# A change to a kernel

A Trainium2 kernel in raw Bass. Each change is traced through the code before it is run; then its result is given, and at the end why.

## The inputs

From the reference program:

~~~python
kernel_name = 'mk_flamingo_gated_d1_seqx_r4_59b707'
~~~

The reference program's inputs, by name, type and shape:

~~~text
x: float32 [4, 512, 256]
ctx_1024: float32 [4, 512, 256]
g_xattn: float32 [1]
g_ffn: float32 [1]
L0_xattn_wq: float32 [256, 256]
L0_xattn_bq: float32 [256]
L0_xattn_wk: float32 [256, 256]
L0_xattn_bk: float32 [256]
L0_xattn_wv: float32 [256, 256]
L0_xattn_bv: float32 [256]
L0_ffn_Wq: float32 [256, 256]
L0_ffn_Wk_c: float32 [256, 64]
L0_ffn_Wv_c: float32 [256, 64]
L0_ffn_Wk: float32 [64, 256]
L0_ffn_Wv: float32 [64, 256]
L0_ffn_Wo: float32 [256, 256]
L0_ffn_W_shared_in: float32 [256, 1024]
L0_ffn_W_shared_out: float32 [512, 256]
L0_ffn_W1_shared: float32 [256, 1024]
L0_ffn_W2_experts: float32 [8, 512, 256]
L0_ffn_Wg_gate: float32 [256, 2]
L0_ffn_We_gate: float32 [256, 8]
L0_ffn_group_bias: float32 [2]
L0_ffn_expert_bias: float32 [8]
L0_ffn_norm1_w: float32 [256]
L0_ffn_norm2_w: float32 [256]
~~~

## The kernel

This version passes the check below. Parts that the changes do not touch are left out, as marked.

~~~python
from contextlib import ExitStack
import numpy as np
import concourse.bass as bass
from concourse import mybir
F32 = mybir.dt.float32
BF16 = mybir.dt.bfloat16
I32 = mybir.dt.int32
U32 = mybir.dt.uint32
ALU = mybir.AluOpType
ACT = mybir.ActivationFunctionType
AX = mybir.AxisListType
P = 128
HG = 4
# ... lines 14 to 23 left out
def ge(eng, sem, value):
    if value > 0:
        eng.wait_ge(sem, value)
def flamingo_block(nc, x, ctx_in, g_xattn, g_ffn, wq, bq, wk, bk, wv, bv,
                   f_wq, f_wkc, f_wvc, f_wk, f_wv, f_wo, f_in, f_out, f_w1, f_w2,
                   f_gg, f_ge, f_gb, f_eb, n1, n2, rope, out):
    B, L, D = x.shape
    NH = 16
    DH = D // NH
    TT = L // P
    CT = D // P
    NG = NH // HG
# ... lines 36 to 47 left out
    STK = NTERM * DH
    KROWS = STK + MPART
    PAIRS = NH * TT // 2
    UNITS = NH * TT
    STEPS = UNITS // NG
    KTS = NG * TT
    SCR = [16 * 5, 16 * 3]
    SC = 1.0 / float(DH) ** 0.5
    VM = DH + 1
    assert (B, L, D, DH, CT, TT, DC, EPG) == (4, 512, 256, 16, 2, 4, 64, 4)
    INST = [("c", 0), ("c", 1), ("c", 2), ("c", 3), ("s", 0), ("s", 1), ("s", 2), ("s", 3)]
    NI = len(INST)
    GROUPS = NI * NG
    N_PAIRS = NI * PAIRS
# ... lines 62 to 78 stand in the diff
    def take_stage(stage, m):
        SLOTS.extend((stage, m, t) for t in range(len(OWNER[kind_of(stage, m)])))
    take_stage("proj", 0)
    take_stage("proj", 1)
    SLOTS.append(("turned", 0))
    for u_ in range(NI * UNITS):
        n_, g_, s_ = u_ // UNITS, u_ // STEPS % NG, u_ % STEPS
# ... lines 86 to 94 stand in the diff
        if key[0] in ("proj", "fa"):
            who = OWNER[kind_of(key[0], key[1])][key[2]]
            done[who] += 1
            FILLED[key] = len(FILLED) + 1
            EMPTIED[key] = (who, done[who])
    def slot_bank(key):
        return ps[:, SCORE_BANKS[SLOT[key] % 3], :]
# ... lines 102 to 105 left out
    for c_, lanes in enumerate(CLASSES):
        for lane in range(2):
            if c_ == 0 or CLASSES[c_ - 1][lane] != lanes[lane]:
                STARTS[lane].append(c_)
            RUN[lane].append(len(STARTS[lane]))
# ... lines 111 to 133 left out
        elif name_ in ("nets", "routed"):
# ... lines 135 to 139 left out
        elif name_ in ("totals", "places"):
# ... lines 141 to 155 left out
    with es:
        def sb(name, shape, dt):
            return es.enter_context(nc.sbuf_tensor(name, shape, dt))
        def sem(name):
            return es.enter_context(nc.semaphore(name))
# ... lines 161 to 164 left out
        fo = sb("fo", [P, CT, D], F32)
# ... lines 166 to 169 left out
        bv_bc = sb("bv_bc", [P, D], F32)
# ... lines 171 to 175 left out
        rope_sb = sb("rope_sb", [P, 2, L], F32)
# ... lines 177 to 179 left out
        before_ = sb("before", [P, P], F32)
# ... lines 181 to 187 left out
        src = [rows[:, i * TT:(i + 1) * TT, 0:D] for i in range(B)]
# ... lines 189 to 192 left out
        sa = [sas[:, i] for i in range(2)]
        nT = sb("nT", [P, CT, L], F32)
        cT = sb("cT", [P, CT, L], F32)
        qk = [sb(f"qk{i}", [P, 2, L], F32) for i in range(2)]
        hT = sb("hT", [P, HT, L], F32)
        rb = [hT[:, 2 * X:2 * X + 2, :] for X in range(2)]
        mix = sb("mix", [P, NPART * 2 * L + 2 * TT * NH * VM], F32)
        pp = mix[:, 0:NPART * 2 * L].bitcast(BF16).rearrange("p (x r o l) -> p x r o l", x=2, r=NPART, o=2)
        parts = [pp[:, i] for i in range(2)]
        vv = mix[:, NPART * 2 * L:].rearrange("p (n t h d) -> p n t h d", n=2, t=TT, h=NH)
        vp = [vv[:, i] for i in range(2)]
# ... lines 204 to 263 left out
        scrs = nc.dram_tensor("scrs", [NT * P, D], F32, kind="Internal").ap()
        s_w = sem("weights_loaded")
# ... lines 266 to 276 left out
        s_src = sem("normed_ready")
        s_tf = sem("stage_tile_full")
        s_tv = sem("stage_tile_emptied_by_dve")
        s_ta = sem("stage_tile_emptied_by_act")
        s_p0 = [sem(f"first_part_ready{i}") for i in range(2)]
# ... lines 282 to 287 stand in the diff
        s_x1 = sem("x1_ready")
        s_pool = sem("pool_chain")
        s_scr = [sem(f"scratch_written{i}") for i in range(2)]
        s_stk = [sem(f"stack_loaded{g}") for g in range(NG)]
        s_vp = sem("values_ready")
# ... lines 293 to 300 left out
        s_pv = sem("value_product")
        s_oc = sem("value_copied")
        s_sa = sem("self_attention_ready")
# ... lines 304 to 338 left out
        class Ring:
            n = 0
            def take(self):
                self.n += 1
                return self.n - 1, 2 + 2 * ((self.n - 1) % 2)
# ... lines 344 to 355 left out
        def _(sp):
# ... lines 357 to 361 left out
            for s_, d_ in ((src[0], wq), (src[1], wk), (sa[0], wv)):
                sp.dma_start(s_[:, 0:CT, :], d_.rearrange("(o p) c -> p o c", p=P)).then_inc(s_wn, 16)
# ... lines 364 to 375 left out
            for d_, s_ in small:
                sp.dma_start(d_, s_, allow_slow_non_contiguous=True).then_inc(s_ws, 16)
# ... lines 378 to 390 left out
            for d_, s_ in large:
                sp.dma_start(d_, s_).then_inc(s_w, 16)
            def next_ctx(b):
                m = INST.index(("c", b - 1))
                sp.wait_ge(s_ta, EMPTIED["proj", m, 3][1])
                load_ctx(b)
            next_ctx(1)
            def stack(n):
                par = n % 2
                for g in range(NG):
                    ge(sp, s_stk[g], (n - 1) * 64)
                def put(X, part, ready):
                    sp.wait_ge(ready[X], n + 1)
                    p_ = parts[X][:, part]
                    if X or Q_PART.count(part) == 1:
                        d_ = (scrk[par, part] if X else scrq[par, Q_PART.index(part)]).rearrange("(o p) t -> p o t", p=P)
                        sp.dma_start(d_, p_).then_inc(s_scr[X], 16)
                        return
                    r = Q_PART.index(part)
                    c = Q_PART.count(part)
                    for o in range(2):
                        d_ = scrq[par, r:r + c, o * P:(o + 1) * P].rearrange("r p t -> p r t")
                        sp.dma_start(d_, p_[:, o, :].unsqueeze(1).to_broadcast([P, c, L])).then_inc(s_scr[0], 16)
                for part, ready in enumerate((s_p0, s_p1, s_spl)):
                    put(0, part, ready)
                    put(1, part, ready)
                for X in range(2):
                    sp.wait_ge(s_scr[X], (n + 1) * SCR[X])
                for g in range(NG):
                    ge(sp, s_sT, ((n - 1) * NG + g + 1) * STEPS)
                    h_ = slice(g * HG, (g + 1) * HG)
                    def heads(scr, terms):
                        return scr[par, 0:terms].rearrange("r (d h) t -> (r d) h t", h=NH)[:, h_]
                    sp.dma_start(qs[0:STK, g], heads(scrq, NTERM)).then_inc(s_stk[g], 16)
                    row = 0
                    for terms in range(NPART, 0, -1):
                        sp.dma_start(ks[row:row + terms * DH, g], heads(scrk, terms)).then_inc(s_stk[g], 16)
                        row += terms * DH
            late = [
                (fin[:, 0], f_in.rearrange("(k p) n -> p k n", p=P)),
                (fin[:, 1], f_w1.rearrange("(k p) n -> p k n", p=P)),
                (fout[:], f_out.rearrange("(k p) n -> p k n", p=P)),
# ... lines 433 to 449 stand in the diff
            def tiles_of(scr, b):
                return scr[b * TT * P:(b + 1) * TT * P].rearrange("(t p) c -> p t c", p=P)
            sp.wait_ge(s_scf, 16 * NT)
            for b in range(B):
                sp.dma_start(srows[:, b * TT:(b + 1) * TT, :], tiles_of(scrf, b)).then_inc(s_srt[b], 16)
# ... lines 455 to 459 left out
            for b in range(B):
                sp.dma_start(src[b], tiles_of(scrs, b)).then_inc(s_ssh, 16)
        @block.gpsimd
        def _(pool):
            k = [0]
            def link(ins):
                k[0] += 1
                ins.then_inc(s_pool, 1)
                pool.wait_ge(s_pool, k[0])
# ... lines 469 to 475 left out
            def row_scale(b, kind):
# ... lines 477 to 480 left out
                pool.wait_ge(s_bst[kind], b + 1)
                pool.tensor_tensor(mdif[:], st[:, :, 1], st[:, :, 4], ALU.subtract)
                pool.tensor_tensor(mean[:], st[:, :, 1], st[:, :, 4], ALU.add)
                link(pool.tensor_tensor(nvar[:], st[:, :, 2], st[:, :, 5], ALU.add))
                pool.tensor_tensor(mdif[:], mdif[:], mdif[:], ALU.mult)
                pool.tensor_scalar(mean[:], mean[:], -0.5, None, ALU.mult)
                link(pool.tensor_scalar(nvar[:], nvar[:], 1.0 / D, 1e-5 if layer else 1e-6, ALU.mult, ALU.add))
                link(pool.tensor_scalar(mdif[:], mdif[:], 0.25, None, ALU.mult))
                link(pool.tensor_tensor(nvar[:], nvar[:], mdif[:], ALU.add))
                if not layer:
                    link(pool.tensor_tensor(mdif[:], mean[:], mean[:], ALU.mult))
                    link(pool.tensor_tensor(nvar[:], nvar[:], mdif[:], ALU.add))
                link(pool.tensor_tensor(sc, nvar[:], mhalf[:], ALU.pow))
                if layer:
                    link(pool.tensor_tensor(shift_[:, 2 * e + b % 2], mean[:], sc, ALU.mult))
                pool.sem_inc(s_ny[kind], 1)
            def split(n):
                pool.wait_ge(s_p0[0], n + 1)
                link(pool.tensor_tensor(qk[0][:], qk[0][:], parts[0][:, 0], ALU.subtract))
                pool.sem_inc(s_r0[0], 1)
                for X in range(2):
# ... lines 502 to 507 stand in the diff
                heads = sa[b % 2][:, :, g * HG * DH:(g + 1) * HG * DH]
                heads_done[0] += 1
                pool.wait_ge(s_hd, heads_done[0])
                link(pool.tensor_scalar(heads, heads, tg[:, 0:1], None, ALU.mult))
                link(pool.tensor_tensor(xs, xs, heads, ALU.add))
                if g == NG - 1:
                    pool.sem_inc(s_x1, 1)
            def stats(m):
                kind, b = INST[m]
                row_scale(b, "x" if kind == "c" else "x1")
            def constants():
                cells = NT * NCLS
                half = cells // 2
# ... lines 521 to 526 left out
                for i in range(2):
                    pool.affine_select(out=upto[:, i, 0:cells], in_=upto[:, i, 0:cells], compare_op=ALU.is_gt, fill=0.0,
                                       base=-half * i, pattern=[[1, cells]], channel_multiplier=-1).then_inc(s_cst, 1)
                    pool.affine_select(out=upto[:, i, cells:], in_=upto[:, i, cells:], compare_op=ALU.is_gt, fill=0.0,
                                       base=-half * i, pattern=[[NT, NCLS]], channel_multiplier=-1).then_inc(s_cst, 1)
# ... lines 532 to 548 left out
            stats(0)
            stats(1)
            pool.memset(stacks[96:P, 1], 1.0).then_inc(s_one, 1)
            pool.wait_ge(s_one, 1)
            split(1)
            constants()
            for n in range(NI):
                for g in range(NG):
                    gi = n * NG + g
# ... lines 558 to 569 stand in the diff
                pool.indirect_dma_start(dst[:], bass.IndirectOffsetOnAxis(ap=place[:, tile:tile + 1], axis=0), source, None).then_inc(done, 16)
            pool.wait_ge(s_plc, 1)
            for t in range(NT):
                spread(scrf, t, rows[:, t, :], s_scf)
            for b in range(B):
# ... lines 575 to 581 left out
            def result_scale(t):
                pool.wait_ge(s_ss, t + 1)
                link(pool.tensor_scalar(rs[:, t:t + 1], ssq[:, t:t + 1], 1.0 / D, 1e-6, ALU.mult, ALU.add))
# ... lines 585 to 600 left out
        def _(act):
            act.wait_ge(s_ws, 16 * N_SMALL)
            nc.scalar.activation(tg[:], gates[:], ACT.Tanh).then_inc(s_tg, 1)
            def copy_values(gi):
                act.wait_ge(s_pv, TT * (gi + 1))
                if gi:
                    act.wait_ge(s_rf, turned[gi - 1])
                nc.scalar.activation(oT[:], ps[:, 6, :], ACT.Copy).then_inc(s_oc, 1)
            def max_turned(gi):
                act.wait_ge(s_mtf, gi + 1)
                ge(act, s_mrow, (gi - 1) * 16 * MPART)
                nc.scalar.activation(mTs[:, gi % 2, :], slot_bank(("turned", gi))[:, 0:L // 2].bitcast(BF16)[0:MPART * HG, :],
                                     ACT.Copy).then_inc(s_mts, 1)
            def max_rows(gi):
                act.wait_ge(s_mts, gi + 1)
                for t in range(MPART):
                    act.dma_start(qs[STK + t:STK + t + 1, gi % NG, :, :],
                                  mTs[t * HG:(t + 1) * HG, gi % 2, :]).then_inc(s_mrow, 16)
            def normalise(m, half):
                kind, b = INST[m]
                norm = "x" if kind == "c" else "x1"
                e = 2 * NORMS.index(norm) + b % 2
                act.wait_ge(s_ny[norm], b + 1)
                for tt in (2 * half, 2 * half + 1):
                    last = nc.scalar.activation(src[b][:, tt, :], xin[b][:, tt, :], ACT.Identity,
                                                bias=shift_[:, e, tt:tt + 1], scale=scale_[:, e, tt:tt + 1])
                last.then_inc(s_src, 1)
# ... lines 628 to 635 stand in the diff
                act.wait_ge(s_r0[X], m + 1)
                nc.scalar.activation(parts[X][:, 1], qk[X][:], ACT.Copy).then_inc(s_p1[X], 1)
            def cross_tile(m, t):
                key = ("proj", m, t)
                if t < 2 * CT:
                    nc.scalar.activation((nT, cT)[t // CT][:, t % CT, :], full(key), ACT.Copy).then_inc(s_ta, 1)
                elif t < 8:
                    X, o = divmod(t - 4, 2)
# ... lines 644 to 651 stand in the diff
                    nc.scalar.activation(nT[:, t, :], full(key), ACT.Copy).then_inc(s_ta, 1)
                elif t == 4:
                    nc.scalar.activation(cT[:, 0, :], full(key), ACT.Copy).then_inc(s_ta, 1)
                elif t >= 7:
                    if t == 7:
                        act.wait_ge(s_pv, (m - 1) * KTS)
                    h = t - 7
                    v = full(key).rearrange("p (t h d) -> p t h d", t=2, h=NH)
                    nc.scalar.activation(vp[m % 2][:, 2 * h:2 * h + 2, :, 0:DH], v, ACT.Copy).then_inc(s_ta, 1)
                    if t == 8:
# ... lines 662 to 675 stand in the diff
                normalise(m, 1)
                project(m)
            second_part(1, 1)
            max_turned(0)
            max_rows(0)
            for n in range(NI):
                for g in range(NG):
                    gi = n * NG + g
                    for s in range(STEPS):
                        u = gi * STEPS + s
                        kt = gi * TT + s // HG
                        act.wait_ge(s_sT, u + 1)
                        if s % HG == 0 and kt >= PROB_SLOTS:
                            act.wait_ge(s_pv, kt - PROB_SLOTS + 1)
                        nc.scalar.activation(prob[:, kt % PROB_SLOTS, s % HG, :], slot_bank(("unit", u)),
                                             ACT.Exp, scale=SC).then_inc(s_exp, 1)
                        if s == AT_COPY and gi > 0:
                            copy_values(gi - 1)
                        if s == AT_MAX and gi + 1 < GROUPS:
# ... lines 695 to 711 stand in the diff
                return end_bank(name, t)
            def end_turn(name, b):
                for c in range(CT):
                    nc.scalar.activation(xT[b][:, c, :], end_full(f"{name}{b}", c), ACT.Copy).then_inc(s_ea, 1)
            def tanh(k, name, b, p):
# ... lines 717 to 719 left out
            def held_shared(b):
                for h in range(TT // 2):
# ... lines 722 to 724 left out
                    nc.scalar.activation(held[:, j % NSTAGE, :], end_full(f"fout{b}", h), ACT.Copy).then_inc(s_ea, 1)
            for name, *at in LAST:
                if name in ("turn", "sorted"):
# ... lines 728 to 735 left out
                elif name == "fa":
                    for c in range(CT):
                        nc.scalar.activation(nT[:, c, :], end_full("fa", c), ACT.Copy).then_inc(s_ea, 1)
# ... lines 739 to 742 left out
            for j, c in enumerate(COPIES):
# ... lines 744 to 746 left out
                nc.scalar.activation(hb[j % 4], hS[:, bass.ds(at, 1)].rearrange("p o c j -> p (o c) j"), ACT.Copy).then_inc(s_hb, 1)
        @block.vector
        def _(dve):
            k = [0]
            def mark(ins):
                k[0] += 1
                ins.then_inc(s_dve, 1)
            def settle():
                dve.wait_ge(s_dve, k[0])
            def link(ins):
                mark(ins)
                settle()
            def ready(s):
                settle()
                dve.sem_inc(s, 1)
# ... lines 762 to 764 left out
            V.memset(vp[0][:, :, :, DH:VM], 1.0).then_inc(s_ini, 1)
            V.memset(vp[1][:, :, :, DH:VM], 1.0).then_inc(s_ini, 1)
            for e in range(EPG):
                V.memset(rank0[:, :, :, e:e + 1], float(e)).then_inc(s_ini, 1)
            def setup():
                for j in range(3):
# ... lines 771 to 775 left out
                    for c in range(CT):
                        V.tensor_copy(wT[:, j, c].rearrange("p (d h) -> p d h", h=NH),
                                      w_[:, c].rearrange("p (h d) -> p d h", h=NH)).then_inc(s_wtd, 1)
                dve.wait_ge(s_ws, 16 * N_SMALL)
                dve.wait_ge(s_tg, 1)
                V.tensor_scalar(n2_bc[:], n2_bc[:], tg[:, 1:2], None, ALU.mult).then_inc(s_ini, 1)
                for w_, raw in [(fq[:, c_, :], hT[:, 0, c_ * D:(c_ + 1) * D]) for c_ in range(CT)] + [(fkv[0:DC, :], hT[0:DC, 1, 0:D])]:
                    for f in range(2):
                        V.tensor_copy(w_[:, f * P:(f + 1) * P].rearrange("p (j h) -> p j h", h=NH),
                                      raw.rearrange("p (h j f) -> p f j h", f=2, j=DH // 2)[:, f]).then_inc(s_ini, 1)
                dve.wait_ge(s_ini, 4 + EPG + 1 + 6)
                dve.sem_inc(s_set, 1)
# ... lines 788 to 792 left out
            def scaled(b, kind, dst, t, w):
                e = 2 * NORMS.index(kind) + b % 2
                dve.wait_ge(s_ny[kind], b + 1)
# ... lines 796 to 798 left out
                settle()
            def stats(m):
                kind, b = INST[m]
                if kind == "c":
# ... lines 803 to 805 left out
                statistics(b, "x" if kind == "c" else "x1", xin[b])
            def rest_of(m, X):
                dve.wait_ge(s_p0[X], m + 1)
                link(V.tensor_tensor(qk[X][:], qk[X][:], parts[X][:, 0], ALU.subtract))
                dve.sem_inc(s_r0[X], 1)
            def later_parts(X):
                link(V.tensor_copy(parts[X][:, 1], qk[X][:]))
                dve.sem_inc(s_p1[X], 1)
                link(V.tensor_tensor(parts[X][:, 2], qk[X][:], parts[X][:, 1], ALU.subtract))
                dve.sem_inc(s_spl[X], 1)
# ... lines 816 to 865 stand in the diff
                scaled(b, "y", src[b], src[b], n1_bc)
                dve.sem_inc(s_xr, 1)
            ring = Ring()
            def row_max(q):
                gi, p = divmod(q, PAIRS // NG)
                h, t2 = p // 2, p % 2
                c, bank = ring.take()
# ... lines 873 to 875 left out
                if p + 1 == PAIRS // NG:
# ... lines 877 to 879 left out
                    mark(V.tensor_tensor(o[:, :, 1, :], m, o[:, :, 0, :], ALU.subtract))
                    ready(s_m2)
            def heads_out(gi):
                kind, b = group_inst(gi)
# ... lines 884 to 890 left out
                V.tensor_tensor(sa[b % 2][:, :, g * HG * DH:(g + 1) * HG * DH].rearrange("p t (h d) -> p t h d", h=HG),
                                o[:, :, :, 0:DH], rec[:].unsqueeze(3).to_broadcast([P, TT, HG, DH]), ALU.mult).then_inc(s_re, 1)
                dve.wait_ge(s_re, c + 1)
                if kind == "c":
                    dve.sem_inc(s_hd, 1)
                elif g == NG - 1:
                    dve.sem_inc(s_sa, 1)
            stats(0)
            setup()
            stats(1)
            rest_of(0, 0)
            later_parts(0)
            project(0)
            later_parts(1)
            project(1)
            for q in range(LEAD):
                row_max(q)
            for n in range(NI):
                for g in range(NG):
                    gi = n * NG + g
                    for s in range(STEPS):
                        q = (gi * STEPS + s) // 2 + LEAD
                        if s % 2 and q < N_PAIRS:
# ... lines 914 to 927 stand in the diff
                dve.wait_ge(s_ef, EAT[name, t] + 1)
                return end_bank(name, t)
            def end_settle(name, t):
                dve.wait_ge(s_ev, end_emptied(name, t)[1])
            ee = ez[:, :, NGRP:NR].rearrange("p t (g e) -> p t g e", g=NGRP)
            el = lg[:, :, NGRP:NR].rearrange("p t (g e) -> p t g e", g=NGRP)
            ohc = oh[:, 0:NT * NCLS].rearrange("p (c t) -> p c t", c=NCLS)
            def route_logits(b):
                logits = end_full(f"router{b}", 0)[:, 0:TT * 16].rearrange("p (t n) -> p t n", t=TT)[:, :, 0:NR]
                V.tensor_tensor(lg[:, b * TT:(b + 1) * TT, :], logits, gb_bc[:].unsqueeze(1).to_broadcast([P, TT, NR]),
                                ALU.add).then_inc(s_ev, 1)
            def route_shift():
                end_settle(f"router{B - 1}", 0)
                mark(V.tensor_tensor(gmx[:], lg[:, :, 0:1], lg[:, :, 1:2], ALU.max))
                link(V.tensor_reduce(emx[:], el, AX.X, ALU.max))
                mark(V.tensor_tensor(zr[:, :, 0:NGRP], lg[:, :, 0:NGRP], gmx[:].to_broadcast([P, NT, NGRP]), ALU.subtract))
                mark(V.tensor_tensor(zr[:, :, NGRP:NR].rearrange("p t (g e) -> p t g e", g=NGRP), el,
# ... lines 945 to 991 left out
            def totals():
# ... lines 993 to 995 left out
                dve.sem_inc(s_tot, 1)
# ... lines 997 to 1036 left out
            def gate(k):
# ... lines 1038 to 1041 left out
                V.scalar_tensor_tensor(out=uu[:, k % 2, :], in0=th[k % 4], scalar=1.0, in1=end_full(f"{name}{b}", 2 * p),
                                       op0=ALU.add, op1=ALU.mult).then_inc(s_ev, 1)
                end_settle(f"{name}{b}", 2 * p)
                V.scalar_tensor_tensor(out=hS[:, b * TT:(b + 1) * TT, p, :], in0=uu[:, k % 2, :].rearrange("p (t j) -> p t j", t=TT),
                                       scalar=0.5, in1=end_full(f"{name}{b}", 2 * p + 1).rearrange("p (t j) -> p t j", t=TT),
                                       op0=ALU.mult, op1=ALU.mult).then_inc(s_ev, 1)
            def border(j):
                r = end_full("borders", j)
                for i in range(2):
# ... lines 1051 to 1054 left out
                    ins = V.scalar_tensor_tensor(out=y, in0=r[:, i * D:(i + 1) * D], scalar=wsel[:, lane, x:x + 1], in1=y,
                                                 op0=ALU.mult, op1=ALU.add)
                    if i:
                        ins.then_inc(s_ev, 1)
# ... lines 1059 to 1061 left out
            def base(t):
# ... lines 1063 to 1065 left out
                V.scalar_tensor_tensor(out=y, in0=r[:, D:2 * D], scalar=wb[:, t, 1:2], in1=y, op0=ALU.mult, op1=ALU.add).then_inc(s_ev, 1)
# ... lines 1067 to 1086 left out
            for h in range(TT // 2):
                add_tile(src[B - 1], h, end_full("fo", h)).then_inc(s_ev, 1)
# ... lines 1089 to 1141 left out
        def _(pe):
# ... lines 1143 to 1151 left out
            def emptied(key):
                if key[0] == "unit":
                    pe.wait_ge(s_exp, key[1] + 1)
                elif key[0] == "turned":
                    pe.wait_ge(s_mts, key[1] + 1)
                else:
                    who, count = EMPTIED[key]
                    pe.wait_ge(s_ta if who == "A" else s_tv, count)
            def take(key):
                k = slots[0]
                slots[0] += 1
                assert SLOTS[k] == key
                if k >= 3:
                    emptied(SLOTS[k - 3])
                return slot_bank(key)
            def turn(o, t, c):
                for tt in range(TT):
                    last = TR(o[:, tt * P:(tt + 1) * P], t[:, tt, c * P:(c + 1) * P], identf[:])
                return last
# ... lines 1171 to 1174 left out
            def row_tile(o, h, w, r, rows):
                for t in range(2):
                    tt = 2 * h + t
                    last = product(o[:, t * D:(t + 1) * D], [(w[:, c, tt * P:(tt + 1) * P], r[:, c, :]) for c in range(rows)])
                return last
            def cross_tile(m, t):
                b = INST[m][1]
                o = take(("proj", m, t))
                if t < CT:
                    if t == 0:
                        pe.wait_ge(s_src, 2 * (m + 1))
                    last = turn(o, src[b], t)
                elif t < 2 * CT:
                    if t == CT:
                        pe.wait_ge(s_ldc, 16 * (b + 1))
                    last = turn(o, ctxs, t - CT)
                elif t < 8:
                    X, f = divmod(t - 4, 2)
                    if f == 0:
                        emptied(("proj", m, 1 + 2 * X))
                        pe.wait_ge(s_wtd, 2 * CT + 1)
                    r = (nT, cT)[X]
                    last = product(o, [(wT[:, X, c, f * P:(f + 1) * P], r[:, c, :]) for c in range(CT)])
                else:
                    last = row_tile(o, t - 8, cT, wT[:, 2], CT)
                last.then_inc(s_tf, 1)
            def self_tile(m, t):
                b = INST[m][1]
                o = take(("proj", m, t))
                if t < CT:
                    if t == 0:
                        pe.wait_ge(s_w, 16 * N_LARGE)
                        pe.wait_ge(s_src, 2 * (m + 1))
                    last = turn(o, src[b], t)
                elif t < 4:
                    if t == 2:
                        emptied(("proj", m, 1))
                    f = t - 2
                    last = product(o, [(fq[:, c, f * P:(f + 1) * P], nT[:, c, :]) for c in range(CT)])
                elif t == 4:
                    last = product(o, [(fkvc[:, c, :], nT[:, c, :]) for c in range(CT)])
                elif t < 7:
                    if t == 5:
                        emptied(("proj", m, 4))
                    f = t - 5
                    last = MM(o, fkv[0:DC, f * P:(f + 1) * P], cT[0:DC, 0, :], start=True, stop=True)
                else:
                    for j in range(2):
                        tt = 2 * (t - 7) + j
                        last = MM(o[:, j * D:(j + 1) * D], cT[DC:2 * DC, 0, tt * P:(tt + 1) * P], fkv[DC:2 * DC, :],
# ... lines 1225 to 1242 stand in the diff
                ge(pe, s_re, c - 1)
                return bank
            def max_pair(q):
                gi, p = divmod(q, PAIRS // NG)
                g = gi % NG
                h, t2 = p // 2, p % 2
                if p == 0:
                    pe.wait_ge(s_stk[g], (gi // NG + 1) * 64)
# ... lines 1251 to 1256 left out
            def turn_max(gi):
                pe.wait_ge(s_m2, gi + 1)
                o = take(("turned", gi))[:, 0:L // 2].bitcast(BF16)
# ... lines 1260 to 1269 left out
            def values(gi, kt):
                n, g = divmod(gi, NG)
                kk = gi * TT + kt
                if kt == 0:
                    ge(pe, s_oc, gi)
                    if g == 0:
                        pe.wait_ge(s_vp, n + 1)
# ... lines 1277 to 1280 left out
                last.then_inc(s_pv, 1)
# ... lines 1282 to 1289 left out
            for n in range(NI):
                for g in range(NG):
                    gi = n * NG + g
                    for s in range(STEPS):
                        u = gi * STEPS + s
# ... lines 1295 to 1297 left out
                        MM(take(("unit", u)), ks[:, g, h, kt * P:(kt + 1) * P], qs[:, g, h, :],
                           start=True, stop=True).then_inc(s_sT, 1)
                        q = u // 2 + LEAD
                        if s % 2 and q < N_PAIRS:
                            max_pair(q)
                        if h == HG - 1 and (kt or gi):
                            values(*((gi, kt - 1) if kt else (gi - 1, TT - 1)))
                        if s == AT_HEADS and gi > 0:
# ... lines 1306 to 1316 stand in the diff
            ends = [0]
            def end_empty(k):
                name, t, who = ETILES[k]
                pe.wait_ge(s_ea if who == "A" else s_ev, end_emptied(name, t)[1])
            def end_take(name, t):
# ... lines 1322 to 1326 left out
                elif k == 0:
                    pe.wait_ge(s_exp, NI * UNITS)
# ... lines 1329 to 1333 left out
            def end_turn(b):
                pe.wait_ge(s_xr, b + 1)
                for c in range(CT):
                    turn(end_take(f"turn{b}", c), src[b], c).then_inc(s_ef, 1)
            def sorted_turn(b):
                pe.wait_ge(s_srt[b], 16)
                for c in range(CT):
                    turn(end_take(f"sorted{b}", c), srows[:, b * TT:(b + 1) * TT, :], c).then_inc(s_ef, 1)
# ... lines 1342 to 1347 left out
            def nets(b, tiles, name="nets"):
                for t in tiles:
                    n, half = divmod(t, 2)
# ... lines 1351 to 1356 left out
            def self_turn():
                pe.wait_ge(s_sa, B)
                for c in range(CT):
                    turn(end_take("fa", c), sa[(B - 1) % 2], c).then_inc(s_ef, 1)
            def self_output_end():
                for h in range(TT // 2):
# ... lines 1363 to 1365 left out
                    row_tile(o, h, nT, fo, CT).then_inc(s_ef, 1)
# ... lines 1367 to 1432 left out
N_SMALL, N_LARGE, N_LATE = 10, 10, 3
# ... lines 1434 to 1442 left out
def kernel(**inputs):
# ... lines 1444 to 1448 left out
    B, L, D = given["x"].shape
    given["rope"] = rope_table(L, 16, 16)
    for name, a in given.items():
        arrays[f"in_{name}_dram"] = a
        args.append(nc.dram_tensor(f"in_{name}_dram", a.shape, mybir.dt.from_np(a.dtype), kind="ExternalInput").ap())
    args.append(nc.dram_tensor("out_dram", (B, L, D), F32, kind="ExternalOutput").ap())
# ... lines 1455 to 1457 left out
~~~

## The check

Each version is built for the chip and then run in the instruction-level simulator with its race detector on. The run must end, and the outputs must be finite and agree with the reference within bounds. A version can fail by a data race, a semaphore race, a deadlock, NaN or inf, wrong values, a read of memory that it has not written, or a refusal by the build. The simulator fills memory that was never written with NaN and refuses most reads of bytes that still belong to an earlier tile.

## Change 1, to the kernel above

~~~diff
--- before.py
+++ after.py
@@ -62,17 +62,35 @@
     N_RING = N_PAIRS + GROUPS
     OWNER = {"c": "A" * 8 + "VV", "s": "AA" + "VV" + "A" + "VV" + "AA", "fa": "AA" + "VV"}
     HOOKS = {}
-    for n in range(NI):
+    def hook(n, step, *what):
+        a = n * UNITS + step
+        HOOKS.setdefault((a // UNITS, a // STEPS % NG, a % STEPS), []).append(what)
+    CROSS_STEPS = [("tile", 0, -10), ("tile", 1, -9), ("tile", 2, -8), ("tile", 3, -7), ("tile", 4, -5), ("tile", 5, -3),
+                   ("tile", 6, -1), ("tile", 7, 1), ("tile", 8, 4), ("tile", 9, 6),
+                   ("empty", 0, -9), ("empty", 1, -8), ("empty", 2, -7), ("empty", 3, -6), ("empty", 4, -4), ("empty", 5, -2),
+                   ("part0", 0, -1), ("empty", 6, 0), ("empty", 7, 2), ("part0", 1, 3), ("part1", 0, 6), ("part1", 1, 10),
+                   ("empty", 8, 5), ("empty", 9, 7),
+                   ("rest", 0, 0), ("rest", 1, 4), ("part2", 0, 6), ("part2", 1, 10)]
+    SELF_STEPS = [("tile", 0, -10), ("tile", 1, -9), ("tile", 4, -6), ("tile", 2, -4), ("tile", 3, -2), ("tile", 5, 0),
+                  ("tile", 6, 1), ("tile", 7, 4), ("tile", 8, 5),
+                  ("empty", 0, -9), ("empty", 1, -8), ("empty", 4, -5), ("empty", 2, -3), ("empty", 3, -1), ("empty", 5, 1),
+                  ("empty", 6, 3), ("empty", 7, 6), ("empty", 8, 7),
+                  ("sum", 0, 0), ("sum", 1, 4), ("part0", 0, 6), ("part0", 1, 10), ("rest", 0, 7), ("rest", 1, 11),
+                  ("part1", 0, 13), ("part1", 1, 16), ("part2", 0, 13), ("part2", 1, 16)]
+    FA_STEPS = [("fatile", 0, 18), ("fatile", 1, 19), ("fatile", 2, 22), ("fatile", 3, 24),
+                ("faempty", 0, 20), ("faempty", 1, 21), ("faempty", 2, 24), ("faempty", 3, 26), ("fastats", 0, 26), ("nf", 0, 36)]
+    SELF_NO = {m: sum(k_ == "s" for k_, _ in INST[:m + 1]) for m in range(NI)}
+    for n in range(1, NI):
         m = n + 1
-        if 2 <= m < NI:
-            HOOKS.setdefault((n, 0, 11), []).append(("stats", m))
-            HOOKS.setdefault((n, 1, 3), []).append(("norm0", m))
-            HOOKS.setdefault((n, 1, 5), []).append(("norm1", m))
-            HOOKS.setdefault((n, 1, 7), []).append(("proj", m))
-            HOOKS.setdefault((n, 1, 9), []).append(("second", m))
-        if n and INST[n - 1][0] == "s":
-            HOOKS.setdefault((n, 0, 13), []).append(("fa", INST[n - 1][1]))
-            HOOKS.setdefault((n, 1, 12), []).append(("nf", INST[n - 1][1]))
+        if m < NI:
+            hook(n, -26, "stats", m, 0)
+            hook(n, -18, "norm", m, 0)
+            hook(n, -16, "norm", m, 1)
+            for what, i, step in (CROSS_STEPS if INST[m][0] == "c" else SELF_STEPS):
+                hook(n, step, what, m, i)
+        if INST[n - 1][0] == "s":
+            for what, i, step in FA_STEPS:
+                hook(n, step, what, INST[n - 1][1], i)
     def kind_of(stage, m):
         return INST[m][0] if stage == "proj" else "fa"
     SLOTS = []
@@ -86,9 +104,9 @@
         SLOTS.append(("unit", u_))
         if s_ == AT_MAX and u_ // STEPS + 1 < GROUPS:
             SLOTS.append(("turned", u_ // STEPS + 1))
-        for stage_, m_ in HOOKS.get((n_, g_, s_), []):
-            if stage_ in ("proj", "fa"):
-                take_stage(stage_, m_)
+        for what_, m_, i_ in HOOKS.get((n_, g_, s_), []):
+            if what_ in ("tile", "fatile"):
+                SLOTS.append(("proj" if what_ == "tile" else "fa", m_, i_))
     SLOT = {key: k for k, key in enumerate(SLOTS)}
     FILLED, EMPTIED, done = {}, {}, {"A": 0, "V": 0}
     for key in SLOTS:
@@ -282,6 +300,8 @@
         s_r0 = [sem(f"first_rest_ready{i}") for i in range(2)]
         s_p1 = [sem(f"second_part_ready{i}") for i in range(2)]
         s_spl = [sem(f"parts_ready{i}") for i in range(2)]
+        s_rot = [sem(f"rotation_ready{i}") for i in range(2)]
+        s_sum = [sem(f"rotated_sum{i}") for i in range(2)]
         s_bst = {n: sem(f"{n}_row_statistics") for n in NORMS}
         s_ny = {n: sem(f"{n}_row_scale_ready") for n in NORMS}
         s_hd = sem("heads_ready")
@@ -433,17 +453,16 @@
             ]
             assert len(late) == N_LATE
             stack(0)
-            stack(1)
             next_ctx(2)
             load_x(2)
             load_x(3)
+            stack(1)
+            next_ctx(3)
             for n in range(2, NI):
                 stack(n)
                 if n - 2 < N_LATE:
                     d_, s_ = late[n - 2]
                     sp.dma_start(d_, s_).then_inc(s_wl, 16)
-                if INST[n] == ("c", 2):
-                    next_ctx(3)
             sp.wait_ge(s_sT, NI * UNITS)
             for e in range(NE):
                 sp.dma_start(w2[:, :, e, :], f_w2[e].rearrange("(k p) n -> p k n", p=P)).then_inc(s_w2, 16)
@@ -502,6 +521,18 @@
                     pool.wait_ge(s_p1[X], n + 1)
                     link(pool.tensor_tensor(parts[X][:, 2], qk[X][:], parts[X][:, 1], ALU.subtract))
                     pool.sem_inc(s_spl[X], 1)
+            def rotated_sum(m, X):
+                pool.wait_ge(s_rot[X], SELF_NO[m])
+                link(pool.tensor_tensor(qk[X][:], qk[X][:], rb[X], ALU.add))
+                pool.sem_inc(s_sum[X], 1)
+            def rest(m, X):
+                pool.wait_ge(s_p0[X], m + 1)
+                link(pool.tensor_tensor(qk[X][:], qk[X][:], parts[X][:, 0], ALU.subtract))
+                pool.sem_inc(s_r0[X], 1)
+            def third_part(m, X):
+                pool.wait_ge(s_p1[X], m + 1)
+                link(pool.tensor_tensor(parts[X][:, 2], qk[X][:], parts[X][:, 1], ALU.subtract))
+                pool.sem_inc(s_spl[X], 1)
             heads_done = [0]
             def add_heads(b, g):
                 xs = xin[b][:, :, g * HG * DH:(g + 1) * HG * DH]
@@ -558,12 +589,16 @@
                     for s in range(STEPS):
                         if s == AT_HEADS and gi > 0 and group_inst(gi - 1)[0] == "c":
                             add_heads(group_inst(gi - 1)[1], (gi - 1) % NG)
-                        for stage, m in HOOKS.get((n, g, s), []):
-                            if stage == "stats":
+                        for what, m, i in HOOKS.get((n, g, s), []):
+                            if what == "stats":
                                 stats(m)
-                            elif stage == "proj":
-                                split(m)
-                            elif stage == "fa":
+                            elif what == "sum":
+                                rotated_sum(m, i)
+                            elif what == "rest":
+                                rest(m, i)
+                            elif what == "part2":
+                                third_part(m, i)
+                            elif what == "fastats":
                                 row_scale(m, "y")
             row_scale(B - 1, "y")
             def spread(dst, tile, source, done):
@@ -628,8 +663,11 @@
             def full(key):
                 act.wait_ge(s_tf, FILLED[key])
                 return slot_bank(key)
-            def first_part(m, X, key):
-                act.wait_ge(s_ta, EMPTIED[key][1])
+            def first_part(m, X):
+                if INST[m][0] == "c":
+                    act.wait_ge(s_ta, EMPTIED["proj", m, 5 + 2 * X][1])
+                else:
+                    act.wait_ge(s_sum[X], SELF_NO[m])
                 ge(act, s_scr[X], m * SCR[X])
                 nc.scalar.activation(parts[X][:, 0], qk[X][:], ACT.Copy).then_inc(s_p0[X], 1)
             def second_part(m, X):
@@ -644,8 +682,6 @@
                     if o == 0:
                         ge(act, s_spl[X], m)
                     nc.scalar.activation(qk[X][:, o, :], full(key), ACT.Identity, bias=bqk[:, X, o:o + 1]).then_inc(s_ta, 1)
-                    if o == 1:
-                        first_part(m, X, key)
             def self_tile(m, t):
                 key = ("proj", m, t)
                 if t < CT:
@@ -662,14 +698,14 @@
                         act.wait_ge(s_ta, EMPTIED[key][1])
                         act.sem_inc(s_vp, 1)
             def project(m):
-                kind = INST[m][0]
-                for t in range(len(OWNER[kind])):
-                    (cross_tile if kind == "c" else self_tile)(m, t)
+                for t in range(len(OWNER["c"])):
+                    cross_tile(m, t)
+                    if t in (5, 7):
+                        first_part(m, (t - 5) // 2)
                 if m:
                     second_part(m, 0)
-            def turned_attention(b):
-                for t in range(CT):
-                    nc.scalar.activation(nT[:, t, :], full(("fa", b, t)), ACT.Copy).then_inc(s_ta, 1)
+            def turned_attention(b, t):
+                nc.scalar.activation(nT[:, t, :], full(("fa", b, t)), ACT.Copy).then_inc(s_ta, 1)
             act.wait_ge(s_wt, 3)
             for m in range(2):
                 normalise(m, 0)
@@ -695,17 +731,17 @@
                             max_turned(gi + 1)
                         if s == AT_ROWS and gi + 1 < GROUPS:
                             max_rows(gi + 1)
-                        for stage, m in HOOKS.get((n, g, s), []):
-                            if stage == "norm0":
-                                normalise(m, 0)
-                            elif stage == "norm1":
-                                normalise(m, 1)
-                            elif stage == "proj":
-                                project(m)
-                            elif stage == "second":
-                                second_part(m, 1)
-                            elif stage == "fa":
-                                turned_attention(m)
+                        for what, m, i in HOOKS.get((n, g, s), []):
+                            if what == "norm":
+                                normalise(m, i)
+                            elif what == "empty" and OWNER[INST[m][0]][i] == "A":
+                                (cross_tile if INST[m][0] == "c" else self_tile)(m, i)
+                            elif what == "part0":
+                                first_part(m, i)
+                            elif what == "part1":
+                                second_part(m, i)
+                            elif what == "faempty" and OWNER["fa"][i] == "A":
+                                turned_attention(m, i)
             copy_values(GROUPS - 1)
             def end_full(name, t):
                 act.wait_ge(s_ef, EAT[name, t] + 1)
@@ -816,50 +852,51 @@
             def full(key):
                 dve.wait_ge(s_tf, FILLED[key])
                 return slot_bank(key)
-            def cross_values(m):
-                ge(dve, s_pv, (m - 1) * KTS)
-                for h in range(TT // 2):
-                    v = full(("proj", m, 8 + h)).rearrange("p (t h d) -> p t h d", t=2, h=NH)
-                    for t in range(2):
-                        ins = V.tensor_tensor(vp[m % 2][:, 2 * h + t, :, 0:DH], v[:, t],
-                                              bv_bc[:].rearrange("p (h d) -> p h d", h=NH), ALU.add)
-                        if t:
-                            ins.then_inc(s_tv, 1)
-                        else:
-                            mark(ins)
-                dve.wait_ge(s_tv, EMPTIED["proj", m, 9][1])
-                ready(s_vp)
-            def rotate(m, X):
-                ge(dve, s_spl[X], m)
-                t = 2 + 3 * X
-                e = full(("proj", m, t))
-                mark(V.tensor_tensor(qk[X][:, 0, :], e, rope_sb[:, 0, :], ALU.mult))
-                V.tensor_tensor(qk[X][:, 1, :], e, rope_sb[:, 1, :], ALU.mult).then_inc(s_tv, 1)
-                o = full(("proj", m, t + 1))
-                mark(V.scalar_tensor_tensor(out=rb[X][:, 0, :], in0=o, scalar=-1.0, in1=rope_sb[:, 1, :],
-                                            op0=ALU.mult, op1=ALU.mult))
-                V.tensor_tensor(rb[X][:, 1, :], o, rope_sb[:, 0, :], ALU.mult).then_inc(s_tv, 1)
-                settle()
-                dve.wait_ge(s_tv, EMPTIED["proj", m, t + 1][1])
-                link(V.tensor_tensor(qk[X][:], qk[X][:], rb[X], ALU.add))
-                ge(dve, s_scr[X], m * SCR[X])
-                link(V.tensor_copy(parts[X][:, 0], qk[X][:]))
-                dve.sem_inc(s_p0[X], 1)
+            def cross_values(m, h):
+                if h == 0:
+                    ge(dve, s_pv, (m - 1) * KTS)
+                v = full(("proj", m, 8 + h)).rearrange("p (t h d) -> p t h d", t=2, h=NH)
+                for t in range(2):
+                    ins = V.tensor_tensor(vp[m % 2][:, 2 * h + t, :, 0:DH], v[:, t],
+                                          bv_bc[:].rearrange("p (h d) -> p h d", h=NH), ALU.add)
+                    if t:
+                        ins.then_inc(s_tv, 1)
+                    else:
+                        mark(ins)
+                if h:
+                    dve.wait_ge(s_tv, EMPTIED["proj", m, 9][1])
+                    ready(s_vp)
+            def rotate(m, X, half):
+                t = 2 + 3 * X + half
+                if half == 0:
+                    ge(dve, s_spl[X], m)
+                    e = full(("proj", m, t))
+                    mark(V.tensor_tensor(qk[X][:, 0, :], e, rope_sb[:, 0, :], ALU.mult))
+                    V.tensor_tensor(qk[X][:, 1, :], e, rope_sb[:, 1, :], ALU.mult).then_inc(s_tv, 1)
+                else:
+                    o = full(("proj", m, t))
+                    mark(V.scalar_tensor_tensor(out=rb[X][:, 0, :], in0=o, scalar=-1.0, in1=rope_sb[:, 1, :],
+                                                op0=ALU.mult, op1=ALU.mult))
+                    V.tensor_tensor(rb[X][:, 1, :], o, rope_sb[:, 0, :], ALU.mult).then_inc(s_tv, 1)
+                    dve.wait_ge(s_tv, EMPTIED["proj", m, t][1])
+                    ready(s_rot[X])
             def project(m):
+                rest_of(m, 1)
+                cross_values(m, 0)
+                cross_values(m, 1)
+            def empty(m, t):
                 if INST[m][0] == "c":
-                    rest_of(m, 1)
-                    cross_values(m)
+                    cross_values(m, t - 8)
                 else:
-                    dve.wait_ge(s_w, 16 * N_LARGE)
-                    rotate(m, 0)
-                    rotate(m, 1)
-                    rest_of(m, 1)
+                    if t == 2:
+                        dve.wait_ge(s_w, 16 * N_LARGE)
+                    rotate(m, (t - 2) // 3, (t - 2) % 3)
             def add_tile(y, h, tile):
                 yy = y[:, 2 * h:2 * h + 2, :]
                 return V.tensor_tensor(yy, yy, tile.rearrange("p (t n) -> p t n", t=2), ALU.add)
-            def self_output(b):
-                for h in range(TT // 2):
-                    add_tile(src[b], h, full(("fa", b, CT + h))).then_inc(s_tv, 1)
+            def self_output(b, t):
+                add_tile(src[b], t - CT, full(("fa", b, t))).then_inc(s_tv, 1)
+            def output_stats(b):
                 dve.wait_ge(s_tv, EMPTIED["fa", b, 3][1])
                 statistics(b, "y", src[b])
             def norm_y(b):
@@ -914,14 +951,16 @@
                             row_max(q)
                         if s == AT_HEADS and gi > 0:
                             heads_out(gi - 1)
-                        for stage, m in HOOKS.get((n, g, s), []):
-                            if stage == "stats":
+                        for what, m, i in HOOKS.get((n, g, s), []):
+                            if what == "stats":
                                 stats(m)
-                            elif stage == "proj":
-                                project(m)
-                            elif stage == "fa":
-                                self_output(m)
-                            elif stage == "nf":
+                            elif what == "empty" and OWNER[INST[m][0]][i] == "V":
+                                empty(m, i)
+                            elif what == "faempty" and OWNER["fa"][i] == "V":
+                                self_output(m, i)
+                            elif what == "fastats":
+                                output_stats(m)
+                            elif what == "nf":
                                 norm_y(m)
             heads_out(GROUPS - 1)
             def end_full(name, t):
@@ -1225,18 +1264,18 @@
                                   start=True, stop=True)
                 last.then_inc(s_tf, 1)
             def project(m):
-                kind = INST[m][0]
-                for t in range(len(OWNER[kind])):
-                    (cross_tile if kind == "c" else self_tile)(m, t)
-            def self_output(b):
-                pe.wait_ge(s_sa, b + 1)
-                for t in range(CT):
-                    turn(take(("fa", b, t)), sa[b % 2], t).then_inc(s_tf, 1)
-                for h in range(TT // 2):
-                    o = take(("fa", b, CT + h))
-                    if h == 0:
+                for t in range(len(OWNER["c"])):
+                    cross_tile(m, t)
+            def self_output(b, t):
+                o = take(("fa", b, t))
+                if t < CT:
+                    if t == 0:
+                        pe.wait_ge(s_sa, b + 1)
+                    turn(o, sa[b % 2], t).then_inc(s_tf, 1)
+                else:
+                    if t == CT:
                         emptied(("fa", b, CT - 1))
-                    row_tile(o, h, nT, fo, CT).then_inc(s_tf, 1)
+                    row_tile(o, t - CT, nT, fo, CT).then_inc(s_tf, 1)
             ring = Ring()
             def ring_bank():
                 c, bank = ring.take()
@@ -1306,11 +1345,11 @@
                             turn_heads(gi - 1)
                         if s == AT_MAX and gi + 1 < GROUPS:
                             turn_max(gi + 1)
-                        for stage, m in HOOKS.get((n, g, s), []):
-                            if stage == "proj":
-                                project(m)
-                            elif stage == "fa":
-                                self_output(m)
+                        for what, m, i in HOOKS.get((n, g, s), []):
+                            if what == "tile":
+                                (cross_tile if INST[m][0] == "c" else self_tile)(m, i)
+                            elif what == "fatile":
+                                self_output(m, i)
             values(GROUPS - 1, TT - 1)
             turn_heads(GROUPS - 1)
             assert slots[0] == len(SLOTS)
~~~

### Trace

1. The diff in its order.
 - Hook tables: stage-wide entries become single entries (`tile`, `empty`, `part0`, `rest`, `fatile`, `faempty` and others) at step offsets, some negative. `hook` maps `a = n * UNITS + step` to (n, g, s).
 - `SLOTS`: one entry per `tile` or `fatile`. It governs the three score banks and the `FILLED` and `EMPTIED` counts.
 - New semaphores `s_rot[2]` and `s_sum[2]`.
 - SP: `load_x(2)`, `load_x(3)` and `next_ctx(2)` go before `stack(1)`, and `next_ctx(3)` goes after it.
 - Pool: `rotated_sum`, `rest`, `third_part` on `qk`, `rb`, `parts`.
 - ACT: `first_part` is separate, tiles are emptied singly, `turned_attention(b, t)` writes `nT`.
 - DVE: `cross_values(m, h)`, `rotate(m, X, half)`, `empty`, `self_output(b, t)`, `output_stats`.
 - PE: `cross_tile` and `self_tile` one at a time, `self_output(b, t)`.

2. Hook arithmetic. UNITS = 16*4 = 64, STEPS = 16, NG = 4. For n = 1, m = 2: `stats` at 64-26 = 38 is (0,2,6); tile 0 at 54 is (0,3,6); `part1` X=1 at 74 is (1,0,10). The last projection is n = 6, m = 7. FA entries exist for n = 5, 6, 7 with b = 0, 1, 2. The PE walks the same list as `SLOTS`, unit first, then turned, then hooks, so `assert SLOTS[k] == key` holds.

3. SP order. `next_ctx(2)` waits for `EMPTIED["proj", 1, 3]`, reached in ACT's prologue. `stack(1)` waits at g = 3 for s_sT of 64. `next_ctx(3)` waits for projection 2 tile 3, emptied at unit 58. Context 3 is first read by tile 2 of m = 3 at unit 128-8 = 120. No cycle. The body of `load_x` and the layout of `xin` are left out, so whether the earlier loads overlap something cannot be settled here.

4. Parts for a cross instance. Can `part0` read half-written `qk`? `act.wait_ge(s_ta, EMPTIED["proj", m, 5 + 2 * X][1])` covers both ACT writes, whose tiles are emptied at -4 and -2 for X = 0. `rest` waits on `s_p0[X]` for m+1 and increments `s_r0[X]`; `second_part` waits for it; `third_part` waits on `s_p1[X]`. The next overwrite of `qk[X]` waits for `s_spl[X]` of m. Rewriting `parts` waits for `s_scr[X]` of m*SCR, and stack(m-1) issues those puts before its head loads. Closed.

5. Rotation. In half 1, DVE waits for `EMPTIED["proj", m, t]`, and `ready(s_rot[X])` settles the marked writes, so all four writes precede the increment. For m = 4, `SELF_NO` is 1; the pool waits for 1, adds `rb[X]` into `qk[X]`, and increments `s_sum[X]`, on which `first_part` waits. The next `rotate` waits for `s_spl[X]`, which the pool gives after its sum, so `rb` is safe. All operands are SBUF, which the pool may access. Closed.

6. Self tile order. Tile 4 (step -6) now precedes tile 2 (step -4), and only tile 2 says `emptied(("proj", m, 1))`. Does tile 4 read `nT` before ACT writes it? Without a turned slot the sequence is tile 1 = k, unit -8 = k+1, unit -7 = k+2, unit -6 = k+3, then tile 4. `take` for unit -6 waits for slot k, which is tile 1, and `s_ta` is cumulative so tile 0 is included. A turned slot between them only moves that wait earlier. The ring itself orders the read.

7. Count order. Self slots run 0,1,4,2,3,5,6,7,8; ACT empties 0,1,4,7,8 and DVE empties 2,3,5,6 in that same relative order. `s_ta` and `s_tv` agree with `EMPTIED`.

8. Ring liveness for cross tiles. The question is whether the PE can need a slot that another engine empties only after seeing later PE work. Tile 0 after unit -10 = k, unit -9 = k+1, tile 1 = k+2, unit -8 = k+3. Unit -8 waits for tile 0, which ACT empties at step -9, after only unit -9. That can proceed. The later cross tiles too are emptied one step after being made.

9. Self tiles 5 and 6. Tile 5 = k, unit 1 = k+1, tile 6 = k+2, unit 2 = k+3, unit 3 = k+4, unit 4 = k+5. Unit 4 waits for tile 6, which DVE empties at step 3 after `row_max`; its `max_pair` is issued by the PE in step 3, before unit 4. That proceeds if no turned slot is taken at step 2 or 3. The value of `AT_MAX` is left out, so nothing is claimed from this place.

10. FA tiles: `("fatile", 0, 18), ("fatile", 1, 19)` with `("faempty", 0, 20), ("faempty", 1, 21)`. First trip: n = 5, b = 0, base unit 320. Slots: unit 338, fa0 = k, unit 339 = k+1, fa1 = k+2, unit 340 = k+3.
 - PE at step 340: `MM(take(("unit", u)), ...)` is k+3, and `if k >= 3: emptied(SLOTS[k - 3])` names fa0. OWNER["fa"] begins "AA", so the wait is on `s_ta` at fa0's count.
 - ACT empties fa0 in the hook of (5,1,4), which is step 340. The same trip begins `act.wait_ge(s_sT, u + 1)` with u = 340, then the Exp, and only then the hook loop. That wait needs 341 units, so it needs unit 340's matmul.
 - The PE waits for ACT's fa0 copy, and ACT waits for the PE's unit 340.

11. Can anything break that cycle? `s_ta` gets one increment per A tile. Projection m = 6's last ACT tiles, 7 and 8, are emptied at steps 6 and 7, so none remains to raise the count to fa0's. `s_sT` comes only from unit matmuls in the PE's order. With a turned slot after unit 339, fa1 becomes k+3 and waits for fa0 at PE step 339, still before unit 340. With one after unit 338 it precedes fa0 and changes nothing. The cycle holds for every `AT_MAX` and every timing.

12. Remaining FA places. Tile 2 at 22 waits for fa1, emptied at 21 if reached; in the first trip `nT` is last read by self tile 3 at -2, and the PE completes in order, so ACT's `s_tf` wait protects the write. The moved `stats` calls use `st`; its guarding lines in `statistics` are left out.

13. Weighing. Data handoffs through `qk`, `rb`, `parts` and `nT` close on the printed lines. The one certain fault is the two-step delay before emptying fa0 with fa1 placed between: a three-slot ring cannot hold it. PE and ACT should stop at unit 340, in the second group of instance 5. The unseen `load_x` and `st` lines leave a small chance that something else is met first. The forecast is a deadlock.

Verdict before the run: it deadlocks (chance of passing: 3 in 100).

### Result

The version deadlocked.

~~~text
DeadlockException: Deadlock detected!
simulate(): machine quiescent with 18 timeline(s) still parked — deadlock:
  Core 0: PE waits for ACT, ACT waits for PE.
  Core 0: PE is stuck at I-6665 (Matmult, kernel.py:1337): stage_tile_emptied_by_act (Sem118) is 35 and must be >= 36. ACT I-1936 (Activation, kernel.py:696) would add 1, but comes 2 instructions after I-1933, where ACT is stu
~~~

## Trying a fix

The message puts PE at a Matmult needing stage_tile_emptied_by_act at 36 while it is 35; its ACT tail is cut off. Four cross projections give 4*8 = 32 ACT copies, and tiles 0, 1 and 4 of m = 4 make 35, so number 36 is self tile 7. That is earlier than the place in steps 10 and 11, but the same slip. Tile 7 = slot k, unit 5 = k+1, tile 8 = k+2, unit 6 = k+3. PE wants tile 7 empty before unit 6, and `("empty", 7, 6)` comes on ACT after unit 6's Exp. A repair must empty a tile one step after it is made. Moving the emptying keeps `SLOTS` unchanged. The FA tiles and self tile 8 have the same two-step delay. Self tile 6 was passed before this stop.

~~~diff
--- before.py
+++ after.py
@@ -75,9 +75,9 @@
                   ("tile", 6, 1), ("tile", 7, 4), ("tile", 8, 5),
                   ("empty", 0, -9), ("empty", 1, -8), ("empty", 4, -5), ("empty", 2, -3), ("empty", 3, -1), ("empty", 5, 1),
-                  ("empty", 6, 3), ("empty", 7, 6), ("empty", 8, 7),
+                  ("empty", 6, 3), ("empty", 7, 5), ("empty", 8, 6),
                   ("sum", 0, 0), ("sum", 1, 4), ("part0", 0, 6), ("part0", 1, 10), ("rest", 0, 7), ("rest", 1, 11),
                   ("part1", 0, 13), ("part1", 1, 16), ("part2", 0, 13), ("part2", 1, 16)]
     FA_STEPS = [("fatile", 0, 18), ("fatile", 1, 19), ("fatile", 2, 22), ("fatile", 3, 24),
-                ("faempty", 0, 20), ("faempty", 1, 21), ("faempty", 2, 24), ("faempty", 3, 26), ("fastats", 0, 26), ("nf", 0, 36)]
+                ("faempty", 0, 19), ("faempty", 1, 20), ("faempty", 2, 23), ("faempty", 3, 25), ("fastats", 0, 26), ("nf", 0, 36)]
     SELF_NO = {m: sum(k_ == "s" for k_, _ in INST[:m + 1]) for m in range(NI)}
     for n in range(1, NI):
~~~

Unit 6 now waits for tile 7, emptied after unit 5, and unit 340 waits for fa0, emptied after unit 339. Even with a turned slot between, no emptying needs later PE work. The orders behind `EMPTIED` stay the same, and tile 7's wait for 48 value products is met by unit 3 of instance 3. The left-out `statistics` body and the unrun later instances remain as risks. A pass is the likelier outcome. Chance of passing: 83 in 100.

The patched version passed the check.

The run confirms that the patched version ends correctly in the simulator; it was not run on a chip. The patch cures the fault and gives up one step of slack before each moved emptying. The moves of self tile 8 and of the FA tiles were not tested alone. "A repair must empty a tile one step after it is made" is too strong: self tile 6 keeps `("tile", 6, 1)` with `("empty", 6, 3)`. "Even with a turned slot between, no emptying needs later PE work" does not hold for self tile 6: a turned slot at step 2 would make unit 3 wait for self tile 6, which DVE empties after a `row_max` that needs the `max_pair` behind unit 3. The pass shows that `AT_MAX`, which is left out, puts none there.

## Why change 1 failed

The deciding rule is the three-bank ring in `take`: whoever empties slot k must not first need slot k+3. Before the change `project` took its tiles in one run with no unit between them, and ACT and DVE each emptied their share in one hook, needing no later unit. The cycle lies in the semaphore waits themselves, so a chip would hang too; this was not run.

The trace in hindsight. The outcome was reached by a wrong cause: step 10 decided it on the FA tiles, but the run stopped earlier, at m = 4.
Step 13: "The one certain fault" is false; tiles 7 and 8 at 4 and 5, with `("empty", 7, 6)`, close an equally certain cycle.
Step 13: "PE and ACT should stop at unit 340, in the second group of instance 5" is false; they stop at unit 198, in the first group of instance 3. Step 9 examined tiles 5 and 6 of the same list and never reached 7 and 8.
The FA cycle of steps 10 and 11 holds in the code but was not reached; the patched version removes it with `("faempty", 0, 19), ("faempty", 1, 20)`.
Step 9's doubt over `AT_MAX` is settled, since the patched version keeps tiles 5 and 6. Steps 3 and 12 left `load_x` and `st` open; the patch leaves both alone and passes.

To carry over. When whole-stage work over a three-bank ring is split into per-step hooks, check every tile in every step list: whatever its engine waits for before emptying it must not be PE work issued at or after the slot three later, be that a unit or a `max_pair`. The earliest failing tile decides where the run stops.
